# A change to a kernel

A Trainium2 kernel in raw Bass. Each change is traced through the code before it is run; then its result is given, and at the end why.

## The inputs

From the reference program:

~~~python
kernel_name = 'mk_adj_ffn_d1_adj_r2_300630'
_drawn_inputs = setup_inputs
def setup_inputs(seed: int=0):
    np.random.seed(seed)
    _w = jnp.asarray
    def _rec_inputs():
        import jax
        import jax.numpy as jnp
        _gk = jax.random.key(seed)
        x = -0.0002928 + 1 * jax.random.normal(jax.random.fold_in(_gk, 1), (64, 128, 128), jnp.float32)
        _a = jax.random.bernoulli(jax.random.fold_in(_gk, 2), 0.0625, (64, 128, 128))
        adj = _a.astype(jnp.int32)
        return (x, adj)
    x, adj = _rec_inputs()
    def _L0_gnn_setup():
        import jax, jax.numpy as jnp
        import numpy as np
        NEG_INF = -9000000000000000.0
        ALPHA = 0.2
        key = jax.random.key(seed)
        k1, k2, k3, k4 = jax.random.split(key, 4)
        B, N, Fin, Fout = (8, 1024, 128, 128)
        h = jax.random.normal(k1, (B, N, Fin), dtype=jnp.float32)
        adj = jax.random.randint(k2, (B, N, N), 0, 2, dtype=jnp.int32)
        W = jax.random.normal(k3, (Fin, Fout), dtype=jnp.float32) * 0.05
        a = jax.random.normal(k4, (2 * Fout, 1), dtype=jnp.float32) * 0.05
        return {'h': h, 'adj': adj, 'W': W, 'a': a}
    _L0_gnn_all = _L0_gnn_setup()
    _L0_gnn_in = {k: v for k, v in _L0_gnn_all.items() if k in ('W', 'a')}
    del _L0_gnn_all
    def _L0_ffn_setup():
        import jax, jax.numpy as jnp
        import numpy as np
        B, T, D, H, E = (16, 2048, 128, 256, 8)
        key = jax.random.key(seed)
        ks = jax.random.split(key, 5)
        x = jax.random.normal(ks[0], (B, T, D), dtype=jnp.float32)
        gate_w = jax.random.normal(ks[1], (D, E), dtype=jnp.float32) * 0.02
        gate_b = jnp.zeros((E,), dtype=jnp.float32)
        W1 = jax.random.normal(ks[2], (E, D, H), dtype=jnp.float32) * 0.02
        b1 = jnp.zeros((E, H), dtype=jnp.float32)
        W2 = jax.random.normal(ks[3], (E, H, D), dtype=jnp.float32) * 0.02
        b2 = jnp.zeros((E, D), dtype=jnp.float32)
        return {'x': x, 'gate_w': gate_w, 'gate_b': gate_b, 'W1': W1, 'b1': b1, 'W2': W2, 'b2': b2}
    _L0_ffn_all = _L0_ffn_setup()
    _L0_ffn_in = {k: v for k, v in _L0_ffn_all.items() if k in ('gate_w', 'gate_b', 'W1', 'b1', 'W2', 'b2')}
    del _L0_ffn_all
    return {'x': x, 'adj': adj, 'L0_gnn_W': _L0_gnn_in['W'], 'L0_gnn_a': _L0_gnn_in['a'], 'L0_ffn_gate_w': _L0_ffn_in['gate_w'], 'L0_ffn_gate_b': _L0_ffn_in['gate_b'], 'L0_ffn_W1': _L0_ffn_in['W1'], 'L0_ffn_b1': _L0_ffn_in['b1'], 'L0_ffn_W2': _L0_ffn_in['W2'], 'L0_ffn_b2': _L0_ffn_in['b2']}
def setup_inputs(seed=0):
    import zlib
    import numpy as np
    out = dict(_drawn_inputs(seed))
    spreads = {'L0_ffn_gate_b': (0.0, 0.49), 'L0_ffn_b1': (0.0, 0.8), 'L0_ffn_b2': (0.0, 0.365)}
    factors = {'L0_ffn_gate_w': 2.783, 'L0_ffn_W1': 6.515, 'L0_ffn_W2': 5.918}
    for name, (base, spread) in spreads.items():
        noise = np.random.default_rng([zlib.crc32(name.encode()), seed]).standard_normal(out[name].shape)
        drawn = base * np.exp(spread * noise) if base else spread * noise
        out[name] = jnp.asarray(drawn.astype(out[name].dtype))
    for name, factor in factors.items():
        out[name] = (out[name] * factor).astype(out[name].dtype)
    return out
~~~

## The kernel

This version passes the check below. Parts that the changes do not touch are left out, as marked.

~~~python
from contextlib import ExitStack
import concourse.bass as bass
from concourse import mybir
F32 = mybir.dt.float32
F32R = mybir.dt.float32r
BF16 = mybir.dt.bfloat16
I32 = mybir.dt.int32
ALU = mybir.AluOpType
ACT = mybir.ActivationFunctionType
AX_X = mybir.AxisListType.X
P = 128
GB = 8
E = 8
HC = 2
NC = E * (E - 1) // 2
REGION = 64 * P
NT = 64
NU = 2 * NT + NC - 1
LATE = NC
UP = 160
AHEAD = 6
WORDS = UP // 2
WE = P + 8 + 2 + 8
WK = P + 8 + 2
SHIFT, RSTD, CW, TOK = P, P + 1, P + 2, P + 2 + E
ROW = TOK + 1
ROW_STEP = 144
B1 = HC * P
W2C = B1 + HC
B2C = W2C + HC * P
WCOLS = B2C + P
XR = 24
WR = 8
HR = 4
XN = 4
ABSENT = -1000.0
XA = 4
XS = 6
TF = 128
FIELD = TF * E
WORD_MAX = ((E - 1) * TF + NT) * FIELD + NT * E + E - 1
HALF_MASK = -(2.0 ** 52)
SLOPE = 0.2
XB = 5
WB = 3
BOUNDED = "a word of the table holds two tiles (0 to 64) and two experts (0 to 7), a field each"
EPS = 1e-5
def build(nc, x, adj, W, a, gate_w, gate_b, W1, b1, W2, b2, out, sorted_rows):
    NG = x.shape[0] // GB
    N_GRAPHS = x.shape[0]
    x_v = x.rearrange("(i g) n d -> i n g d", g=GB)
    adj_v = adj.rearrange("(i g) n m -> i n g m", g=GB)
    out_v = out.rearrange("g n d -> (g n) d")
    with ExitStack() as ctx:
        def sb(name, shape, dt=F32):
            return ctx.enter_context(nc.sbuf_tensor(name, shape, dt))
        def sem(name):
            return ctx.enter_context(nc.semaphore(name))
        wh_ps = ctx.enter_context(nc.psum_tensor("wh_ps", [P, 3, 512], F32))
        at_ps = ctx.enter_context(nc.psum_tensor("at_ps", [P, 3, 512], F32))
        q_ps = ctx.enter_context(nc.psum_tensor("q_ps", [P, 1024], F32))
        ident = sb("ident", [P, P])
        mask_diag = sb("mask_diag", [P, P], BF16)
        mask_rows = sb("mask_rows", [32, P], BF16)
        ones_bf = sb("ones_bf", [P, 512], BF16)
        earlier = sb("earlier", [P, P], BF16)
        selector_raw = sb("selector_raw", [32, 2 * GB, P])
        selector = sb("selector", [32, 2 * GB, P], F32R)
        place_i = sb("place_i", [P, E], I32)
        place = sb("place", [P, E])
        class_i = sb("class_i", [P, NC], I32)
        class_no = sb("class_no", [P, NC])
        region_i = sb("region_i", [P, NC], I32)
        region = sb("region", [P, NC])
        first_i = sb("first_i", [P, NC], I32)
        pair = sb("pair", [P, 2, NC])
        expert_no = sb("expert_no", [P, E])
        member = sb("member", [P, 2, E, NC])
        lower = sb("lower", [P, E, E])
        slot_i = sb("slot_i", [P, NT], I32)
        slot_no = sb("slot_no", [P, NT])
        unit_i = sb("unit_i", [P, UP], I32)
        unit_no = sb("unit_no", [P, UP])
        value_cols = sb("value_cols", [P, 2, E + 1], BF16)
        part_i = sb("part_i", [P, 1], I32)
        part = sb("part", [P, 1])
        minus_half = sb("minus_half", [P, 2 * GB])
        half_col = sb("half_col", [P, 1])
        centre = sb("centre", [P, P])
        w_raw = sb("w_raw", [P, P])
        wT = sb("wT", [P, P])
        gate_raw = sb("gate_raw", [P, E])
        gate_a = sb("gate_a", [P, E + 2])
        w_ext = sb("w_ext", [P, WE])
        gb_row = sb("gb_row", [P, E])
        b1_rows = sb("b1_rows", [E * HC, P])
        b2_raw = sb("b2_raw", [65, E, P])
        b2_part = sb("b2_part", [65, E, P], BF16)
        b2_rest = sb("b2_rest", [65, E, P])
        experts = sb("experts", [P, E, WCOLS])
        unit_w = sb("unit_w", [P, WR, W2C])
        unit_x = sb("unit_x", [P, XS, P])
        xnT = sb("xnT", [P, NT + 1, P])
        xin = xnT[:, 1:1 + XB * GB, :].rearrange("n (b g) d -> n b g d", g=GB)
        adj_sb = sb("adj_sb", [P, 2, GB * P], I32)
        mask = sb("mask", [P, 2, GB * P], BF16)
        bn = sb("bn", [P, 2 * GB, 6])
        stat = sb("stat", [P, 6, 2 * GB])
        minus_mean = sb("minus_mean", [P, GB, 2])
        rstd = sb("rstd", [P, 2, 2 * GB])
        bn_start = sb("bn_start", [P, 4, GB, 6])
        stat_start = sb("stat_start", [P, 5, GB])
        rstd_start = sb("rstd_start", [P, 4, GB])
        xT = sb("xT", [P, GB, P])
        wh = sb("wh", [P, WB, GB, WK + 1])
        x_gate = sb("x_gate", [P, N_GRAPHS, E])
        s_cols = sb("s_cols", [P, 2, 2, GB], F32R)
        s_rows = sb("s_rows", [32, P], F32R)
        scores = sb("scores", [P, GB * P])
        lrelu = sb("lrelu", [P, GB * P])
        less_max = sb("less_max", [P, GB])
        probs = sb("probs", [P, GB, P])
        probsT = sb("probsT", [P, GB, P])
        rowinv = sb("rowinv", [P, GB])
        rows = sb("rows", [P, N_GRAPHS + 1, ROW_STEP])
        logits = sb("logits", [P, N_GRAPHS, E])
        r_exp = sb("r_exp", [P, GB, E])
        key = sb("key", [P, GB, E])
        top = sb("top", [P, GB, E])
        key2 = sb("key2", [P, GB, E])
        top2 = sb("top2", [P, GB, E])
        weight = sb("weight", [P, GB, E])
        small = sb("small", [P, 16, GB])
        chosen = sb("chosen", [P, GB + 1, NC], BF16)
        rank = sb("rank", [P, 2, GB + 1, NC])
        slot = sb("slot", [P, GB, NC])
        pos_f = sb("pos_f", [P, GB])
        pos = sb("pos", [P, N_GRAPHS], I32)
        count = sb("count", [P, NC])
        cum = sb("cum", [P, 2, NC])
        before = sb("before", [P, NC])
        skip = sb("skip", [P, NC])
        passed = sb("passed", [P, 16, NC])
        row_f = sb("row_f", [P, 16])
        row_of = sb("row_of", [P, NT], I32)
        bounds = sb("bounds", [P, 2])
        until = sb("until", [P, NC])
        here = sb("here", [P, NC])
        here_e = sb("here_e", [P, E, NC])
        used = sb("used", [P, E])
        used_before = sb("used_before", [P, E, E])
        place_in = sb("place_in", [P, E])
        used_total = sb("used_total", [P, 1], BF16)
        unit_at = sb("unit_at", [P, E])
        units = sb("units", [P, E, UP], BF16)
        odd_units = sb("odd_units", [1, WORDS])
        table = sb("table", [1, WORDS], I32)
        xn = sb("xn", [P, XN, P])
        hid = sb("hid", [P, HR, HC, P])
        consts = sem("consts")
        x_loaded = [sem(f"x_loaded{k}") for k in range(XB)]
        adj_loaded = [sem(f"adj_loaded{k}") for k in range(2)]
        gnn_loaded = sem("gnn_loaded")
        gb_loaded = sem("gb_loaded")
        experts_loaded = sem("experts_loaded")
        b2_loaded = sem("b2_loaded")
        centre_ready = sem("centre_ready")
        filled = sem("filled")
        setup_pe = sem("setup_pe")
        setup_act = sem("setup_act")
        b2_step = sem("b2_step")
        start_step = sem("start_step")
        ln_step = sem("ln_step")
        rstd_start_ready = sem("rstd_start_ready")
        rstd_ready = sem("rstd_ready")
        mask_ready = sem("mask_ready")
        xT_done = sem("xT_done")
        xT_ready = sem("xT_ready")
# ... lines 179 to 206 left out
        xn_ready = sem("xn_ready")
        xnT_done = sem("xnT_done")
        xnT_ready = sem("xnT_ready")
        unit_ready = sem("unit_ready")
        up_done = sem("up_done")
        hid_ready = sem("hid_ready")
        down_done = sem("down_done")
        o_added = sem("o_added")
        o_stored = sem("o_stored")
        LS = 4
        LN = 4
        RT = 20
        PL = 3
        def bank(ps, g):
            return ps[:, g // 3, :], g % 3
        def expert_in(word, k):
            return within(word >> 17 if k == 0 else word & (E - 1), E - 1)
        def tile_times(word, k, size):
            if k == 0:
                return within((word & ((TF - 1) * FIELD)) // 64 * (size * 64 // FIELD), NT * size)
            return within((word & ((TF - 1) * E)) * (size // E), NT * size)
        def of_unit(ps, n, width):
            return ps[:, n // 2 % 3, n % 2 * width:(n % 2 + 1) * width]
        def pair_end(n):
            return min(n // 2 * 2 + 2, NU)
        def within(value, most):
            return nc.s_assert_within(value, 0, most, skip_runtime_bounds_check_because=BOUNDED)
        block = ctx.enter_context(nc.Block())
        @block.sync
        def _(sp):
            def load_x(g):
                if g >= XB:
                    sp.wait_ge(x1_ready, g - XB + 1)
                sp.dma_start(xin[:, g % XB, :, :], x_v[g]).then_inc(x_loaded[g % XB], 16)
            def load_adj(g):
                if g >= 2:
                    sp.wait_ge(mask_ready, g - 1)
                sp.dma_start(adj_sb[:, g % 2, :].rearrange("n (g m) -> n g m", g=GB), adj_v[g])\
                    .then_inc(adj_loaded[g % 2], 16)
            load_x(0)
            sp.dma_start(w_raw[:, :], W).then_inc(gnn_loaded, 16)
            sp.dma_start(gate_raw[:, :], gate_w).then_inc(gnn_loaded, 16)
            sp.dma_start(gate_a[:, E:E + 1], a[0:P, :]).then_inc(gnn_loaded, 16)
            sp.dma_start(gate_a[:, E + 1:E + 2], a[P:2 * P, :]).then_inc(gnn_loaded, 16)
            sp.dma_start(b1_rows[:, :], b1.rearrange("e (c p) -> (e c) p", c=HC)).then_inc(gnn_loaded, 16)
            load_adj(0)
            load_x(1)
            load_adj(1)
            load_x(2)
            sp.dma_start(gb_row[:, :], gate_b.rearrange("(o e) -> o e", o=1).broadcast_to([P, E])).then_inc(gb_loaded, 16)
            sp.dma_start(experts[:, :, 0:B1], W1.rearrange("e d h -> d e h")).then_inc(experts_loaded, 16)
            w2_v = W2.rearrange("e (c p) d -> c p e d", c=HC)
            for c in range(HC):
                sp.dma_start(experts[:, :, W2C + c * P:W2C + (c + 1) * P], w2_v[c]).then_inc(experts_loaded, 16)
            b2_v = b2.rearrange("(o e) d -> o e d", o=1)
            sp.wait_ge(filled, 2)
            for k in range(3):
                sp.dma_start(b2_raw[32 * k:32 * k + 1, :, :], b2_v).then_inc(b2_loaded, 16)
            load_x(3)
            load_x(4)
            for g in range(2, NG):
                load_adj(g)
                if g + 3 < NG:
                    load_x(g + 3)
            sp.wait_ge(o_stored, 16 * NT)
        @block.gpsimd
        def _(pool):
            def rstd_of_start(g):
                pool.wait_ge(start_step, LS * g + LS)
                nc.gpsimd.tensor_tensor(rstd_start[:, g, :], stat_start[:, 4, :], minus_half[:, 0:GB], ALU.pow)\
                    .then_inc(rstd_start_ready, 1)
# ... lines 278 to 303 left out
            for hi in range(2, E + 1):
# ... lines 305 to 307 left out
                nc.gpsimd.memset(pair[:, 0, at:at + n], float(E - hi))
                nc.gpsimd.iota(class_i[:, at:at + n], pattern=[[1 if rising else -1, n]],
                               base=at if rising else at + n - 1, channel_multiplier=0)
                nc.gpsimd.iota(first_i[:, at:at + n], pattern=[[-1 if rising else 1, n]],
                               base=E - 1 if rising else E - n, channel_multiplier=0).then_inc(consts, 1)
            pool.wait_ge(consts, 13)
            nc.gpsimd.tensor_copy(place[:, :], place_i[:, :])
# ... lines 315 to 318 left out
            def sort_rows(first, last):
                for t in range(first, last):
                    nc.gpsimd.indirect_dma_start(
                        out=sorted_rows, out_offset=bass.IndirectOffsetOnAxis(ap=pos[:, t:t + 1], axis=0),
                        in_=rows[:, t + 1, 0:ROW], in_offset=None).then_inc(rows_sorted, 16)
            def rstd_of(i):
                w = GB if i + 4 >= NG else 2 * GB
                pool.wait_ge(ln_step, LN * i + LN)
                if i >= 2:
                    pool.wait_ge(wh_ready, min(i + 3, NG))
                nc.gpsimd.tensor_tensor(rstd[:, i % 2, 0:w], stat[:, 5, 0:w], minus_half[:, 0:w], ALU.pow)\
                    .then_inc(rstd_ready, 1)
# ... lines 331 to 350 left out
            def store_tile(q):
                pool.wait_ge(o_added, min(2 * q + LATE + 1, NU))
                nc.gpsimd.indirect_dma_start(
                    out=out_v, out_offset=bass.IndirectOffsetOnAxis(ap=rows[:, q + 1, TOK:TOK + 1].bitcast(I32), axis=0),
                    in_=rows[:, q + 1, 0:P], in_offset=None).then_inc(o_stored, 16)
# ... lines 356 to 358 left out
            for q in range(NT):
                load_tile(q)
                if q >= first_store and (q - first_store) % 2 == 1:
                    store_tile(stored)
                    stored += 1
# ... lines 364 to 366 left out
        def _(act):
            def make_mask(g):
                act.wait_ge(adj_loaded[g % 2], 16 * (g // 2) + 16)
                if g >= 2:
                    act.wait_ge(scores_done, 2 * (g - 1))
                nc.scalar.activation(mask[:, g % 2, :], adj_sb[:, g % 2, :], ACT.Sign, bias=half_col[:, :], scale=-1.0)\
                    .then_inc(mask_ready, 1)
            def copy_xT(g, h):
                act.wait_ge(xT_done, 2 * g + h + 1)
                if g >= 1:
                    act.wait_ge(wh_done, g)
                nc.scalar.activation(xT[:, 4 * h:4 * h + 4, :].rearrange("d g n -> d (g n)"), q_ps[:, h * 512:(h + 1) * 512],
                                     ACT.Copy).then_inc(xT_ready, 1)
            def copy_wh(g):
                act.wait_ge(wh_done, g + 1)
                if g < 4:
                    act.wait_ge(rstd_start_ready, g + 1)
                    by = rstd_start[:, g, :]
                else:
                    act.wait_ge(rstd_ready, g - 3)
                    by = rstd[:, g % 2, GB:2 * GB]
# ... lines 388 to 399 left out
            def copy_s(g):
                act.wait_ge(s_done, g + 1)
                if g >= 1:
                    act.wait_ge(scores_done, 2 * g)
                nc.scalar.activation(s_rows[:, :], q_ps[0:32, 0:P], ACT.Copy).then_inc(s_ready, 1)
            def copy_scores(g, h):
                act.wait_ge(scores_done, 2 * g + h + 1)
                if g >= 1:
                    act.wait_ge(lrelu_ready, 2 * (g - 1) + h + 1)
                nc.scalar.activation(scores[:, h * 512:(h + 1) * 512], q_ps[:, h * 512:(h + 1) * 512], ACT.Copy)\
                    .then_inc(scores_copied, 1)
# ... lines 411 to 420 left out
            def copy_probsT(g, h):
                act.wait_ge(probsT_done, 2 * g + h + 1)
                if g >= 1 and h == 0:
                    act.wait_ge(attn_done, 3 * g)
                nc.scalar.activation(probsT[:, 4 * h:4 * h + 4, :].rearrange("m g n -> m (g n)"),
                                     q_ps[:, h * 512:(h + 1) * 512], ACT.Copy).then_inc(probsT_ready, 1)
            def exp_router(g):
                act.wait_ge(router_step, RT * g + 5)
                nc.scalar.activation(r_exp[:, :, :], logits[:, g * GB:(g + 1) * GB, :], ACT.Exp).then_inc(router_exp, 1)
            def copy_rank(g):
                act.wait_ge(rank_done, g + 1)
                if g >= 2:
                    act.wait_ge(place_step, PL * (g - 1))
                nc.scalar.activation(rank[:, g % 2, :, :].rearrange("n g c -> n (g c)"), q_ps[:, 0:(GB + 1) * NC], ACT.Copy)\
                    .then_inc(rank_ready, 1)
# ... lines 436 to 455 left out
            for i in range(NG):
                if 1 <= i and i + 1 < NG:
                    copy_s(i + 1)
                exp(i)
                if 1 <= i and i + 1 < NG:
                    copy_scores(i + 1, 0)
                    copy_scores(i + 1, 1)
# ... lines 463 to 485 left out
            def gelu(n):
                act.wait_ge(up_done, pair_end(n))
                if n >= HR:
                    act.wait_ge(down_done, n - HR + 1)
                for c in range(HC):
                    last = nc.scalar.activation(hid[:, n % HR, c, :], of_unit(wh_ps, n, HC * P)[:, c * P:(c + 1) * P], ACT.Gelu,
                                                bias=unit_w[:, n % WR, B1 + c:B1 + c + 1])
                last.then_inc(hid_ready, 1)
            def normalise(q):
                act.wait_ge(tile_loaded[q % XR], 16 * (q // XR) + 16)
                if q >= XN:
                    act.wait_ge(xnT_done, q - XN + 1)
                t = rows[:, q + 1, :]
                nc.scalar.activation(xn[:, q % XN, :], t[:, 0:P], ACT.Identity, bias=t[:, SHIFT:SHIFT + 1],
                                     scale=t[:, RSTD:RSTD + 1]).then_inc(xn_ready, 1)
            def copy_xnT(q):
                act.wait_ge(xnT_done, q + 1)
                nc.scalar.activation(xnT[:, q + 1, :], q_ps[:, (q % 2) * 512:(q % 2) * 512 + P], ACT.Copy)\
                    .then_inc(xnT_ready, 1)
            for q in range(5):
                normalise(q)
                if q >= 2:
                    copy_xnT(q - 2)
            for n in range(NU):
                gelu(n)
                if n % 2 == 1:
# ... lines 512 to 516 left out
        def _(dve):
# ... lines 518 to 545 left out
            def leaky(g, h):
                cols = slice(h * 512, (h + 1) * 512)
                dve.wait_ge(scores_copied, 2 * g + h + 1)
                if g >= 1:
                    dve.wait_ge(exp_ready, 2 * (g - 1) + h + 1)
                nc.vector.scalar_tensor_tensor(out=lrelu[:, cols], in0=scores[:, cols], scalar=SLOPE, in1=scores[:, cols],
                                               op0=ALU.mult, op1=ALU.max).then_inc(lrelu_ready, 1)
            def row_max(g, h):
                dve.wait_ge(lrelu_ready, 2 * g + h + 1)
                nc.vector.tensor_reduce(less_max[:, 4 * h:4 * h + 4],
                                        lrelu[:, h * 512:(h + 1) * 512].rearrange("n (g m) -> n g m", g=4), AX_X, ALU.max,
                                        negate=True).then_inc(max_ready, 1)
            def softmax_shift(g):
                leaky(g, 0)
                leaky(g, 1)
                row_max(g, 0)
                row_max(g, 1)
            def row_sums(g, b):
                n = 3 if b < 2 else 2
                dve.wait_ge(attn_done, 3 * g + b + 1)
                nc.vector.reciprocal(rowinv[:, 3 * b:3 * b + n],
                                     at_ps[:, b, 0:n * (WK + 1)].rearrange("n (k c) -> n k c", k=n)[:, :, WK])\
                    .then_inc(rowinv_ready, 1)
# ... lines 569 to 586 left out
            def of_x1(i, k):
                if k == 0:
                    dve.wait_ge(x1_ready, i + 1)
                last = nc.vector.bn_stats(bn[:, k, :], rows[:, 1 + i * GB + k, 0:P])
                if k == GB - 1 and i + 4 >= NG:
                    last.then_inc(ln_step, 1)
            def of_x(i, k):
                g = i + 4
                if k == 0:
                    dve.wait_ge(x_loaded[g % XB], 16 * (g // XB) + 16)
                last = nc.vector.bn_stats(bn[:, GB + k, :], xin[:, g % XB, k, :])
                if k == GB - 1:
                    last.then_inc(ln_step, 1)
            def norms(i):
                w = GB if i + 4 >= NG else 2 * GB
                if i >= 1:
                    dve.wait_ge(rstd_ready, i)
# ... lines 604 to 619 left out
            def over_e(t):
                return t[:, :, None].broadcast_to([P, GB, E])
            def of(t, g):
                return t[:, g * GB:(g + 1) * GB]
            def step(g, n):
                dve.wait_ge(router_step, RT * g + n)
# ... lines 626 to 632 left out
            def gate_scale(g):
                step(g, 1)
                nc.vector.tensor_tensor(of(logits, g), of(logits, g), over_e(rstd[:, g % 2, 0:GB]), ALU.mult)\
                    .then_inc(router_step, 1)
            def gate_bias(g):
                step(g, 2)
                nc.vector.tensor_tensor(of(logits, g), of(logits, g), gb_row[:, None, :].broadcast_to([P, GB, E]), ALU.add)\
                    .then_inc(router_step, 1)
            def gate_max(g):
                step(g, 3)
                nc.vector.tensor_reduce(m1, of(logits, g), AX_X, ALU.max).then_inc(router_step, 1)
            def gate_shift(g):
                step(g, 4)
                nc.vector.tensor_tensor(of(logits, g), of(logits, g), over_e(m1), ALU.subtract).then_inc(router_step, 1)
            def first_keys(g):
                step(g, 5)
                nc.vector.scalar_tensor_tensor(out=kk, in0=of(logits, g), scalar=0.0, in1=places, op0=ALU.is_ge, op1=ALU.mult)\
                    .then_inc(router_step, 1)
            def first_place(g):
                step(g, 6)
                nc.vector.tensor_reduce(k1, kk, AX_X, ALU.max).then_inc(router_step, 1)
            def first_is(g):
                step(g, 7)
                nc.vector.tensor_tensor(tt, places, over_e(k1), ALU.is_equal).then_inc(router_step, 1)
            def exp_total(g):
                dve.wait_ge(router_exp, g + 1)
                nc.vector.tensor_reduce(total, ex, AX_X, ALU.add).then_inc(router_step, 1)
            def others(g):
                step(g, 9)
                nc.vector.scalar_tensor_tensor(out=kk, in0=tt, scalar=-2.0, in1=ex, op0=ALU.mult, op1=ALU.add)
                nc.vector.reciprocal(p1, total).then_inc(router_step, 1)
            def second_max(g):
                step(g, 10)
                nc.vector.tensor_reduce(e2, kk, AX_X, ALU.max).then_inc(router_step, 1)
            def second_is(g):
                step(g, 11)
                nc.vector.tensor_tensor(kk2, kk, over_e(e2), ALU.is_ge).then_inc(router_step, 1)
            def second_keys(g):
                step(g, 12)
                nc.vector.tensor_tensor(kk2, kk2, places, ALU.mult)
                nc.vector.tensor_tensor(ww, ex, over_e(p1), ALU.mult).then_inc(router_step, 1)
            def second_place(g):
                step(g, 13)
                nc.vector.tensor_reduce(k2, kk2, AX_X, ALU.max).then_inc(router_step, 1)
            def pair_order(g):
                step(g, 14)
                nc.vector.tensor_tensor(hi, k1, k2, ALU.max)
                nc.vector.tensor_tensor(lo, k1, k2, ALU.min)
                nc.vector.tensor_tensor(tt2, places, over_e(k2), ALU.is_equal).then_inc(router_step, 1)
            def pair_sides(g):
                step(g, 15)
                nc.vector.scalar_tensor_tensor(out=tri, in0=hi, scalar=-3.0, in1=hi, op0=ALU.add, op1=ALU.mult)
                nc.vector.tensor_tensor(tt2, tt2, tt, ALU.add).then_inc(router_step, 1)
            def pair_class(g):
                step(g, 16)
                nc.vector.scalar_tensor_tensor(out=cls, in0=tri, scalar=0.5, in1=lo, op0=ALU.mult, op1=ALU.add)\
                    .then_inc(router_step, 1)
                nc.vector.tensor_tensor(rows[:, 1 + g * GB:1 + (g + 1) * GB, CW:CW + E], tt2, ww, ALU.mult)\
                    .then_inc(router_step, 1)
            def pair_chosen(g):
                step(g, 18)
                nc.vector.tensor_tensor(chosen[:, 0:GB, :], class_no[:, None, :].broadcast_to([P, GB, NC]),
                                        cls[:, :, None].broadcast_to([P, GB, NC]), ALU.is_equal).then_inc(router_step, 2)
            def slots(g):
                dve.wait_ge(rank_ready, g + 1)
                nc.vector.tensor_tensor(slot[:, :, :], rank[:, g % 2, 0:GB, :], chosen[:, 0:GB, :], ALU.mult)\
                    .then_inc(place_step, 1)
            def sum_slots(g):
                dve.wait_ge(place_step, PL * g + 1)
                nc.vector.tensor_reduce(pos_f[:, :], slot[:, :, :], AX_X, ALU.add).then_inc(place_step, 1)
            def store_slots(g):
                dve.wait_ge(place_step, PL * g + 2)
                nc.vector.tensor_copy(pos[:, g * GB:(g + 1) * GB], pos_f[:, :]).then_inc(place_step, 1)
# ... lines 706 to 779 left out
            for i in range(NG):
                if i == 0:
                    for b in range(3):
                        row_sums(0, b)
                        for k in range(3 * b, min(3 * b + 3, GB)):
                            x1(0, k)
                    gates(0)
# ... lines 787 to 795 left out
                    split_s(2)
                else:
                    rows_and_first(i)
                    if i + 1 < NG:
# ... lines 800 to 810 left out
                    nc.vector.tensor_tensor(b2_rest[:, :, :], b2_raw[:, :, :], b2_part[:, :, :], ALU.subtract)\
                        .then_inc(b2_step, 1)
                    dve.wait_ge(b2_step, 3)
                    nc.vector.tensor_copy(b2_part[:, :, :], b2_rest[:, :, :]).then_inc(b2_step, 1)
                    dve.wait_ge(b2_step, 4)
                    nc.vector.tensor_copy(experts[32:33, :, B2C:WCOLS], b2_part[32:33, :, :])
                    nc.vector.tensor_tensor(b2_raw[:, :, :], b2_rest[:, :, :], b2_part[:, :, :], ALU.subtract)\
                        .then_inc(b2_step, 1)
                    dve.wait_ge(b2_step, 5)
                    nc.vector.tensor_copy(experts[64:65, :, B2C:WCOLS], b2_raw[64:65, :, :]).then_inc(b2_step, 1)
            slots(NG - 2)
            sum_slots(NG - 2)
            store_slots(NG - 2)
            gate_sum(NG - 1)
            gate_scale(NG - 1)
            gate_bias(NG - 1)
            gate_max(NG - 1)
            gate_shift(NG - 1)
            first_keys(NG - 1)
            first_place(NG - 1)
            first_is(NG - 1)
            exp_total(NG - 1)
            others(NG - 1)
            second_max(NG - 1)
            second_is(NG - 1)
            second_keys(NG - 1)
            second_place(NG - 1)
            pair_order(NG - 1)
            pair_sides(NG - 1)
            pair_class(NG - 1)
            pair_chosen(NG - 1)
            slots(NG - 1)
            sum_slots(NG - 1)
            store_slots(NG - 1)
            base = rank[:, (NG - 1) % 2, GB, :]
            def table_wait(n):
                dve.wait_ge(table_step, n)
            nc.vector.tensor_tensor(cum[:, 0, :], base, region[:, :], ALU.subtract)
            nc.vector.tensor_copy(slot_no[:, :], slot_i[:, :])
            nc.vector.tensor_copy(unit_no[:, :], unit_i[:, :])
            nc.vector.tensor_scalar(expert_no[:, :], place[:, :], -1.0, float(E), ALU.mult, ALU.add)
            nc.vector.tensor_scalar(value_cols[:, 0, E:E + 1], part[:, :], 1.0, None, ALU.add)
            nc.vector.tensor_scalar(value_cols[:, 1, E:E + 1], part[:, :], float(E), float(E), ALU.mult, ALU.add)
            nc.vector.tensor_scalar(bounds[:, 0:1], part[:, :], float(P), None, ALU.mult)
            nc.vector.tensor_scalar(bounds[:, 1:2], part[:, :], float(P), float(P), ALU.mult, ALU.add).then_inc(table_step, 1)
            table_wait(1)
            nc.vector.tensor_scalar(value_cols[:, 0, 0:E], expert_no[:, :], float(TF), None, ALU.mult)
            nc.vector.tensor_copy(value_cols[:, 1, 0:E], expert_no[:, :])
            nc.vector.tensor_tensor(lower[:, :, :], expert_no[:, None, :].broadcast_to([P, E, E]),
                                    expert_no[:, :, None].broadcast_to([P, E, E]), ALU.is_lt)
            for k in range(2):
                nc.vector.tensor_tensor(member[:, k, :, :], pair[:, None, k, :].broadcast_to([P, E, NC]),
                                        expert_no[:, :, None].broadcast_to([P, E, NC]), ALU.is_equal)
            nc.vector.tensor_scalar(skip[:, :], cum[:, 0, :], -1.0, float(REGION), ALU.mult, ALU.add).then_inc(table_step, 1)
            k = 0
            for step in (1, 2, 4, 8, 16):
                table_wait(2 + k)
                nc.vector.tensor_copy(cum[:, (k + 1) % 2, 0:step], cum[:, k % 2, 0:step])
                nc.vector.tensor_tensor(cum[:, (k + 1) % 2, step:NC], cum[:, k % 2, step:NC], cum[:, k % 2, 0:NC - step],
                                        ALU.add).then_inc(table_step, 1)
                k += 1
            after = cum[:, k % 2, :]
            table_wait(7)
            def find_rows(c):
                if c >= 1:
                    dve.wait_ge(rows_known, c)
                at = slot_no[:, 16 * c:16 * c + 16]
                nc.vector.tensor_tensor(passed[:, :, :], at[:, :, None].broadcast_to([P, 16, NC]),
                                        after[:, None, :].broadcast_to([P, 16, NC]), ALU.is_ge).then_inc(table_step, 1)
                table_wait(3 * c + 8)
                nc.vector.tensor_tensor(passed[:, :, :], passed[:, :, :], skip[:, None, :].broadcast_to([P, 16, NC]),
                                        ALU.mult).then_inc(table_step, 1)
                table_wait(3 * c + 9)
                nc.vector.tensor_reduce(row_f[:, :], passed[:, :, :], AX_X, ALU.add).then_inc(table_step, 1)
                table_wait(3 * c + 10)
                nc.vector.tensor_tensor(row_of[:, 16 * c:16 * c + 16], at, row_f[:, :], ALU.add).then_inc(rows_known, 1)
            for c in range(4):
                find_rows(c)
            nc.vector.tensor_tensor(before[:, :], after, skip[:, :], ALU.add)
            nc.vector.tensor_scalar(until[:, :], after, bounds[:, 1:2], None, ALU.min)
            nc.vector.tensor_tensor(member[:, 0, :, :], member[:, 0, :, :], member[:, 1, :, :], ALU.add)\
                .then_inc(table_step, 1)
            table_wait(20)
            nc.vector.tensor_scalar(before[:, :], before[:, :], -float(REGION), bounds[:, 0:1], ALU.add, ALU.max)\
                .then_inc(table_step, 1)
            table_wait(21)
            nc.vector.tensor_tensor(here[:, :], before[:, :], until[:, :], ALU.is_lt).then_inc(table_step, 1)
            table_wait(22)
            nc.vector.tensor_tensor(here_e[:, :, :], member[:, 0, :, :], here[:, None, :].broadcast_to([P, E, NC]), ALU.mult)\
                .then_inc(table_step, 1)
            table_wait(23)
            nc.vector.tensor_reduce(used[:, :], here_e[:, :, :], AX_X, ALU.max).then_inc(table_step, 1)
            table_wait(24)
            with nc.allow_low_precision("a count of experts, 8 at most"):
                nc.vector.tensor_reduce(used_total[:, :], used[:, :], AX_X, ALU.add).then_inc(table_step, 1)
            nc.vector.tensor_tensor(used_before[:, :, :], lower[:, :, :], used[:, None, :].broadcast_to([P, E, E]), ALU.mult)\
                .then_inc(table_step, 1)
            table_wait(26)
            nc.vector.tensor_reduce(place_in[:, :], used_before[:, :, :], AX_X, ALU.add).then_inc(table_step, 1)
            table_wait(27)
            nc.vector.scalar_tensor_tensor(out=place_in[:, :], in0=used[:, :], scalar=ABSENT, in1=place_in[:, :],
                                           op0=ALU.mult, op1=ALU.add).then_inc(table_step, 1)
            table_wait(28)
            dve.wait_ge(starts_done, 1)
            nc.vector.tensor_tensor(unit_at[:, :], place_in[:, :], wh_ps[:, 2, 0:1].broadcast_to([P, E]), ALU.add)\
                .then_inc(table_step, 1)
            table_wait(29)
            nc.vector.tensor_tensor(units[:, :, :], unit_no[:, None, :].broadcast_to([P, E, UP]),
                                    unit_at[:, :, None].broadcast_to([P, E, UP]), ALU.is_equal).then_inc(table_step, 1)
            dve.wait_ge(table_done, 1)
            nc.vector.tensor_copy(odd_units[0:1, :], wh_ps[0:1, 1, 0:WORDS]).then_inc(table_step, 1)
            table_wait(31)
            nc.vector.scalar_tensor_tensor(out=table[0:1, :], in0=wh_ps[0:1, 0, 0:WORDS], scalar=float(FIELD),
                                           in1=odd_units[0:1, :], op0=ALU.mult, op1=ALU.add).then_inc(table_ready, 1)
            rows_flat = rows[:, :, :].rearrange("n t w -> n (t w)")
            xnT_flat = xnT[:, :, :].rearrange("n t w -> n (t w)")
            def copy_weights(n, e):
                nc.vector.tensor_copy(unit_w[:, n % WR, :], experts[:, bass.ds(e, 1), 0:W2C]).then_inc(unit_ready, 1)
            def load_word(j):
                return nc.values_load(table[0:1, j:j + 1], engines=[mybir.EngineType.DVE], min_val=0, max_val=WORD_MAX,
                                      skip_runtime_bounds_check_because=BOUNDED)
            def copy_x(n, word):
                at = tile_times(word, n % 2, P)
                dve.wait_ge(xnT_ready, min(n // 2 + 1, NT))
                nc.vector.tensor_copy(unit_x[:, n % XS, :], xnT_flat[:, bass.ds(at, P)]).then_inc(unit_ready, 1)
            def combine(n, word):
                at = tile_times(word, n % 2, ROW_STEP)
                e = expert_in(word, n % 2)
                dve.wait_ge(down_done, pair_end(n))
                if n >= 1:
                    dve.wait_ge(o_added, n)
                o = rows_flat[:, bass.ds(at, P)]
                nc.vector.scalar_tensor_tensor(out=o, in0=of_unit(at_ps, n, P), scalar=rows_flat[:, bass.ds(at + e + CW, 1)],
                                               in1=o, op0=ALU.mult, op1=ALU.add).then_inc(o_added, 1)
            dve.wait_ge(table_ready, 1)
            dve.wait_ge(setup_act, 3)
            dve.wait_ge(experts_loaded, 48)
            words = [load_word(j) for j in range(AHEAD // 2 + 1)]
            for n in range(AHEAD):
                copy_weights(n, expert_in(words[n // 2], n % 2))
            for n in range(XA):
                copy_x(n, words[n // 2])
            for j in range((NU + 1) // 2):
                n = 2 * j
                for k in range(2):
                    if n + k + AHEAD < NU:
                        copy_weights(n + k + AHEAD, expert_in(words[j + AHEAD // 2], k))
                    if n + k + XA < NU:
                        copy_x(n + k + XA, words[j + XA // 2])
                if n + 2 + AHEAD < NU:
                    words.append(load_word(j + 1 + AHEAD // 2))
                for k in range(2):
                    if n + k < NU:
                        combine(n + k, words[j])
        @block.tensor
        def _(pe):
            def keep_busy(count):
                for _ in range(count):
                    nc.tensor.matmul(q_ps[:, 0:512], ones_bf[:, 0:P], ones_bf[:, :], start=True, stop=True)
            pe.wait_ge(filled, 1)
            keep_busy(10)
            pe.wait_ge(centre_ready, 1)
            pe.wait_ge(gnn_loaded, 80)
            nc.tensor.matmul(wh_ps[:, 0, 0:P], centre[:, :], w_raw[:, :], start=True, stop=True)
            nc.tensor.matmul(wh_ps[:, 0, P:2 * P], w_raw[:, :], centre[:, :], start=True, stop=True).then_inc(setup_pe, 1)
            nc.tensor.matmul(wh_ps[:, 0, 2 * P:2 * P + E], centre[:, :], gate_raw[:, :], start=True, stop=True)\
                .then_inc(setup_pe, 1)
            nc.tensor.transpose(wh_ps[:, 1, 16:16 + E * HC], b1_rows[:, :], ident[0:E * HC, 0:E * HC])
            pe.wait_ge(setup_act, 1)
            nc.tensor.matmul(wh_ps[:, 1, 0:E + 2], wT[:, :], gate_a[:, :], start=True, stop=True).then_inc(setup_pe, 1)
            def turn_x(g):
                pe.wait_ge(x_loaded[g % XB], 16 * (g // XB) + 16)
                for h in range(2):
                    if g == 1:
                        pe.wait_ge(scores_copied, 1 + h)
                    elif g == 2:
                        pe.wait_ge(scores_copied, 3 + h)
                    elif g == 3:
                        pe.wait_ge(xT_ready, 5 + h)
                    elif g >= 4:
                        pe.wait_ge(probsT_ready, 2 * (g - 3) + 1 + h)
                        if g >= 5 and h == 0:
                            pe.wait_ge(rank_ready, g - 4)
                    for k in range(4 * h, 4 * h + 4):
                        last = nc.tensor.transpose(q_ps[:, k * P:(k + 1) * P], xin[:, g % XB, k, :], ident[:, :])
                    last.then_inc(xT_done, 1)
            def project(g):
                if g >= 1:
                    pe.wait_ge(wh_ready, g)
                else:
                    pe.wait_ge(setup_act, 3)
                for k in range(GB):
                    if k % 4 == 0:
                        pe.wait_ge(xT_ready, 2 * g + 1 + k // 4)
                    dst, o = bank(wh_ps, k)
                    last = nc.tensor.matmul(dst[:, o * WE:(o + 1) * WE], xT[:, k, :], w_ext[:, :], start=True, stop=True)
                last.then_inc(wh_done, 1)
            def score(g):
                pe.wait_ge(split_step, 2 * g + 2)
                if g == 0:
                    pe.wait_ge(consts, 6)
                if g == 0:
                    pe.wait_ge(xT_ready, 2)
                elif g == 1:
                    pe.wait_ge(probsT_ready, 2)
                elif g + 1 < NG:
                    pe.wait_ge(xT_ready, 2 * (g + 2))
                else:
                    pe.wait_ge(probsT_ready, 2 * (g - 1))
                    pe.wait_ge(rank_ready, g - 3)
                nc.tensor.transpose(q_ps[0:32, 0:P], s_cols[:, :, :, :].bitcast(F32).rearrange("n h w g -> n (h w g)"),
                                    ident[:, :]).then_inc(s_done, 1)
                pe.wait_ge(s_ready, g + 1)
                pe.wait_ge(mask_ready, g + 1)
                for h in range(2):
                    cols = slice(h * 512, (h + 1) * 512)
                    nc.tensor.matmul(q_ps[:, cols], mask_rows[:, :], ones_bf[0:32, :], start=True, stop=False)
                    nc.tensor.matmul(q_ps[:, cols], mask_diag[:, :], mask[:, g % 2, cols], start=False, stop=False)
                    nc.tensor.matmul(q_ps[:, cols], s_rows[:, :],
                                     selector[:, h * 4:(h + 1) * 4, :].rearrange("k g m -> k (g m)"), start=False, stop=False)
                    for k in range(h * 4, (h + 1) * 4):
                        last = nc.tensor.matmul(q_ps[:, k * P:(k + 1) * P], selector[:, GB + k, :], s_rows[:, :],
                                                start=False, stop=(k % 4 == 3))
                    last.then_inc(scores_done, 1)
            def attend(g):
                for h in range(2):
                    pe.wait_ge(exp_ready, 2 * g + 1 + h)
                    if g == 0:
                        pe.wait_ge(xT_ready, 3 + h)
                    else:
                        pe.wait_ge(scores_copied, 2 * min(g + 1, NG - 1) + 1 + h)
                    for k in range(4 * h, 4 * h + 4):
                        last = nc.tensor.transpose(q_ps[:, k * P:(k + 1) * P], probs[:, k, :], ident[:, :])
                    last.then_inc(probsT_done, 1)
                if g >= 1:
                    pe.wait_ge(logits_ready, g)
                for h in range(2):
                    pe.wait_ge(probsT_ready, 2 * g + 1 + h)
                    for k in range(4 * h, 4 * h + 4):
                        dst, o = bank(at_ps, k)
                        last = nc.tensor.matmul(dst[:, o * (WK + 1):(o + 1) * (WK + 1)], probsT[:, k, :], wh[:, g % WB, k, :],
                                                start=True, stop=True)
                        if k in (2, 5, 7):
                            last.then_inc(attn_done, 1)
            def count_ranks(g):
                pe.wait_ge(router_step, RT * (g + 1))
                if g >= 1:
                    pe.wait_ge(rank_ready, g)
                start_at = region if g == 0 else rank[:, (g - 1) % 2, GB, :]
                flat = chosen[:, :, :].rearrange("n g c -> n (g c)")
                nc.tensor.matmul(q_ps[:, 0:(GB + 1) * NC], earlier[:, :], flat[:, :], start=True, stop=False)
                for s in range(1, GB + 1):
                    nc.tensor.matmul(q_ps[:, s * NC:(GB + 1) * NC], ones_bf[:, 0:P], flat[:, 0:(GB + 1 - s) * NC],
                                     start=False, stop=False)
                nc.tensor.matmul(q_ps[:, 0:(GB + 1) * NC].rearrange("n (g c) -> n g c", c=NC), ident[:, :],
                                 start_at[:, None, :].broadcast_to([P, GB + 1, NC]), start=False, stop=True)\
                    .then_inc(rank_done, 1)
            turn_x(0)
            project(0)
            keep_busy(8)
            score(0)
            turn_x(1)
            project(1)
            keep_busy(8)
            for i in range(NG):
                if 1 <= i and i + 1 < NG:
                    score(i + 1)
                attend(i)
                if i == 0:
                    score(1)
                    turn_x(2)
                    project(2)
                if i >= 2:
                    count_ranks(i - 2)
                if i + 3 < NG:
                    turn_x(i + 3)
                    project(i + 3)
            count_ranks(NG - 2)
            count_ranks(NG - 1)
            pe.wait_ge(table_step, 25)
            nc.tensor.matmul(wh_ps[:, 2, 0:1], earlier[:, :], used_total[:, :], start=True, stop=True).then_inc(starts_done, 1)
            pe.wait_ge(table_step, 30)
            for odd in range(2):
                for e in range(E):
                    nc.tensor.matmul(wh_ps[0:1, odd, 0:WORDS], value_cols[:, odd, E:E + 1], units[:, e, odd:UP:2], start=(e == 0),
                                     stop=False)
                for e in range(1, E):
                    last = nc.tensor.matmul(wh_ps[0:1, odd, 0:WORDS], value_cols[:, odd, e:e + 1], units[:, e, odd:UP:2],
                                            start=False, stop=(e == E - 1))
            last.then_inc(table_done, 1)
            experts_bf = experts[:, :, :].bitcast(BF16)
            def turn(q):
                pe.wait_ge(xn_ready, q + 1)
                if q >= 2:
                    pe.wait_ge(xnT_ready, q - 1)
                nc.tensor.transpose(q_ps[:, (q % 2) * 512:(q % 2) * 512 + P], xn[:, q % XN, :], ident[:, :]).then_inc(xnT_done, 1)
            def unit_copies(n):
                if n < XA:
                    return AHEAD + n + 1
                return n + 1 + min(n - XA + 1 + AHEAD, NU)
            def up(n):
                pe.wait_ge(unit_ready, unit_copies(n))
                if n >= 6:
                    pe.wait_ge(hid_ready, pair_end(n - 6))
                for c in range(HC):
                    last = nc.tensor.matmul(of_unit(wh_ps, n, HC * P)[:, c * P:(c + 1) * P], unit_w[:, n % WR, c * P:(c + 1) * P],
                                            unit_x[:, n % XS, :], start=True, stop=True)
                last.then_inc(up_done, 1)
            def load_word(j):
                return nc.values_load(table[0:1, j:j + 1], engines=[mybir.EngineType.PE], min_val=0, max_val=WORD_MAX,
                                      skip_runtime_bounds_check_because=BOUNDED)
            def down(n, word):
                e = expert_in(word, n % 2)
                pe.wait_ge(hid_ready, n + 1)
                if n == 0:
                    pe.wait_ge(b2_step, 6)
                    pe.wait_ge(experts_loaded, 48)
                if n >= 6:
                    pe.wait_ge(o_added, pair_end(n - 6))
                b2_rows = experts_bf[0:65, bass.ds(e, 1), 2 * B2C + 1:2 * WCOLS:2]
                nc.tensor.matmul(of_unit(at_ps, n, P), ones_bf[0:65, 0:P], b2_rows, start=True, stop=False)
                for c in range(HC):
                    last = nc.tensor.matmul(of_unit(at_ps, n, P), hid[:, n % HR, c, :],
                                            experts[:, bass.ds(e, 1), W2C + c * P:W2C + (c + 1) * P],
                                            start=False, stop=(c == HC - 1))
                last.then_inc(down_done, 1)
            for q in range(3):
                turn(q)
            pe.wait_ge(table_ready, 1)
            words = [load_word(j) for j in range(2)]
            up(0)
            up(1)
            for j in range((NU + 1) // 2):
                n = 2 * j
                if j + 3 < NT:
                    turn(j + 3)
                for k in range(2, 4):
                    if n + k < NU:
                        up(n + k)
                if n + 4 < NU:
                    words.append(load_word(j + 2))
                for k in range(2):
                    if n + k < NU:
                        down(n + k, words[j])
_INS = ["x", "adj", "L0_gnn_W", "L0_gnn_a", "L0_ffn_gate_w", "L0_ffn_gate_b", "L0_ffn_W1", "L0_ffn_b1", "L0_ffn_W2",
        "L0_ffn_b2"]
def kernel(**inputs):
    import numpy as np
    import concourse.bacc as bacc
    from concourse.bass_utils import run_bass_kernel_spmd
    nc = bacc.Bacc("TRN2", target_bir_lowering=False, num_devices=1)
    arrays, args = {}, []
    for name in _INS:
        v = np.ascontiguousarray(inputs[name])
        arrays[f"in_{name}"] = v
        args.append(nc.dram_tensor(f"in_{name}", v.shape, mybir.dt.from_np(v.dtype), kind="ExternalInput").ap())
    out = nc.dram_tensor("out_x", inputs["x"].shape, F32, kind="ExternalOutput").ap()
    sorted_rows = nc.dram_tensor("sorted_rows", (NC * REGION, ROW), F32, kind="Internal").ap()
    build(nc, *args, out, sorted_rows)
    r = run_bass_kernel_spmd(nc, [arrays], core_ids=[0])
    return r.results[0]["out_x"]
~~~

## The check

Each version is built for the chip and then run in the instruction-level simulator with its race detector on. The run must end, and the outputs must be finite and agree with the reference within bounds. A version can fail by a data race, a semaphore race, a deadlock, NaN or inf, wrong values, a read of memory that it has not written, or a refusal by the build. The simulator fills memory that was never written with NaN and refuses most reads of bytes that still belong to an earlier tile.

## Change 1, to the kernel above

~~~diff
--- before.py
+++ after.py
@@ -30,12 +30,11 @@
 B2C = W2C + HC * P
 WCOLS = B2C + P
 XR = 24
-WR = 8
+WR = 7
 HR = 4
 XN = 4
 ABSENT = -1000.0
-XA = 4
-XS = 6
+XS = 7
 TF = 128
 FIELD = TF * E
 WORD_MAX = ((E - 1) * TF + NT) * FIELD + NT * E + E - 1
@@ -948,20 +947,15 @@
             words = [load_word(j) for j in range(AHEAD // 2 + 1)]
             for n in range(AHEAD):
                 copy_weights(n, expert_in(words[n // 2], n % 2))
-            for n in range(XA):
+            for n in range(AHEAD):
                 copy_x(n, words[n // 2])
-            for j in range((NU + 1) // 2):
-                n = 2 * j
-                for k in range(2):
-                    if n + k + AHEAD < NU:
-                        copy_weights(n + k + AHEAD, expert_in(words[j + AHEAD // 2], k))
-                    if n + k + XA < NU:
-                        copy_x(n + k + XA, words[j + XA // 2])
-                if n + 2 + AHEAD < NU:
-                    words.append(load_word(j + 1 + AHEAD // 2))
-                for k in range(2):
-                    if n + k < NU:
-                        combine(n + k, words[j])
+            for n in range(NU):
+                if n + AHEAD < NU:
+                    copy_weights(n + AHEAD, expert_in(words[(n + AHEAD) // 2], n % 2))
+                    copy_x(n + AHEAD, words[(n + AHEAD) // 2])
+                if n % 2 == 0 and n + 2 + AHEAD < NU:
+                    words.append(load_word((n + 2 + AHEAD) // 2))
+                combine(n, words[n // 2])
         @block.tensor
         def _(pe):
             def keep_busy(count):
@@ -1101,17 +1095,14 @@
             experts_bf = experts[:, :, :].bitcast(BF16)
             def turn(q):
                 pe.wait_ge(xn_ready, q + 1)
-                if q >= 2:
+                if 2 <= q < 5:
                     pe.wait_ge(xnT_ready, q - 1)
                 nc.tensor.transpose(q_ps[:, (q % 2) * 512:(q % 2) * 512 + P], xn[:, q % XN, :], ident[:, :]).then_inc(xnT_done, 1)
             def unit_copies(n):
-                if n < XA:
-                    return AHEAD + n + 1
-                return n + 1 + min(n - XA + 1 + AHEAD, NU)
+                return AHEAD + n + 1 if n < AHEAD else 2 * n + 2
             def up(n):
-                pe.wait_ge(unit_ready, unit_copies(n))
-                if n >= 6:
-                    pe.wait_ge(hid_ready, pair_end(n - 6))
+                if n % 2 == 0:
+                    pe.wait_ge(unit_ready, unit_copies(pair_end(n) - 1))
                 for c in range(HC):
                     last = nc.tensor.matmul(of_unit(wh_ps, n, HC * P)[:, c * P:(c + 1) * P], unit_w[:, n % WR, c * P:(c + 1) * P],
                                             unit_x[:, n % XS, :], start=True, stop=True)
@@ -1121,11 +1112,12 @@
                                       skip_runtime_bounds_check_because=BOUNDED)
             def down(n, word):
                 e = expert_in(word, n % 2)
-                pe.wait_ge(hid_ready, n + 1)
+                if n % 2 == 0:
+                    pe.wait_ge(hid_ready, pair_end(n))
                 if n == 0:
                     pe.wait_ge(b2_step, 6)
                     pe.wait_ge(experts_loaded, 48)
-                if n >= 6:
+                if n >= 6 and n % 2 == 0 and n + 2 >= NU:
                     pe.wait_ge(o_added, pair_end(n - 6))
                 b2_rows = experts_bf[0:65, bass.ds(e, 1), 2 * B2C + 1:2 * WCOLS:2]
                 nc.tensor.matmul(of_unit(at_ps, n, P), ones_bf[0:65, 0:P], b2_rows, start=True, stop=False)
~~~

### Trace

1. The diff, in order.
 - Constants: WR 8 to 7 (ring `unit_w`), XS 6 to 7 (ring `unit_x`), XA removed. NU = 2*64+28-1 = 155, AHEAD = 6.
 - DVE: the prologue copies x for units 0 to 5. The loop runs per unit: weights n+6, x n+6, perhaps a word, then `combine(n)`.
 - `turn`: the `xnT_ready` wait stays only for q = 2, 3, 4 (q_ps banks).
 - `unit_copies`: new formula for `unit_ready`.
 - `up`: one `unit_ready` wait per pair. The `hid_ready` wait (wh_ps banks) goes.
 - `down`: one `hid_ready` wait per pair. The `o_added` wait (at_ps banks) stays only for n = 154.

2. Space and names. `unit_w` loses 258*4 = 1032 bytes per partition and `unit_x` gains 512, so the total shrinks. All printed uses of XA are gone. No operand shape changes.

3. Is a word always loaded before use? The start gives words 0 to 3. Trip n=0 uses words[3], then loads word (0+8)//2 = 4. Trip n=1 uses words[3], and trip n=2 uses words[4] then loads 5. The last load is at n=146 (154 < 155), word 77. Trips n=147 and n=148 copy units 153 and 154, from words[76] and words[77]. The parity n % 2 equals (n+6) % 2, so the field is right. At most five words are live ahead, as before the change.

4. Do the `unit_ready` counts match? The prologue gives 6 weights then 6 x copies, so unit n < 6 is complete at 6+n+1. Each later unit adds two: 12+2(n-5) = 2n+2. `up(0)` waits `unit_copies(1)` = 8, `up(4)` waits 12, `up(6)` waits `unit_copies(7)` = 16, and `up(154)` waits `unit_copies(154)` = 310. The total produced is 12+149*2 = 310. The odd `up` follows the even one, whose wait covers both units of the pair. The counts are exact.

5. Can a ring of 7 be overwritten early? Trip n writes slot (n+6)%7, last held by unit n-1. Its readers are the `up(n-1)` matmuls and, for `unit_w`, the bias of `gelu(n-1)`. DVE has already executed `combine(n-1)`, which waits `dve.wait_ge(down_done, pair_end(n))` for its own unit. That `down` follows `hid_ready` for the pair, and each `gelu` follows `up_done` for the pair. Examples: n=1 writes slot 0 after down_done >= 2; n=148 writes unit 154 into slot 0, held by unit 147, after down_done >= 148. At n=0 slot 6 is fresh. The prologue writes slots 0 to 5 only. Both rings are protected.

6. Who protects wh_ps now? Pair p writes bank p%3, last read by the gelus of pair p-3, the later being gelu(2p-5). `up(2p)` is issued in trip j=p-1, after `down(2p-4)` waited hid_ready >= 2p-2, which means gelu(2p-3). For p=3: `up(6)` follows hid_ready >= 4 and needs 2. For p=77: `up(154)` follows `down(150)` with hid_ready >= 152 and needs 150. The removed wait was implied with two units to spare.

7. Does `turn(q)` for q >= 5 overwrite a q_ps bank still being copied? It needs copy_xnT(q-2). It is issued in trip j=q-3, after `down(2q-8)` waited hid_ready >= 2q-6, so gelu(2q-7) has finished. The ACT lines after `if n % 2 == 1:` are left out. The printed prologue does `copy_xnT` 0 to 2 and the PE turns j+3 per pair, which sets one copy_xnT per pair from 3 on: copy_xnT(m+3) after gelu(2m+1). With m=q-5, copy_xnT(q-2) comes after gelu(2q-9) and before gelu(2q-8). For q=5, copy_xnT(3) lies between gelu(1) and gelu(2), and hid_ready >= 4 is held. The Trainium skill's PSUM page calls the ScalarE queue strict FIFO. Completion order is also what `last.then_inc(hid_ready, 1)` uses to cover the first of its two activations. For q=63 the PE holds hid_ready >= 120 and copy_xnT(61) precedes gelu(118). Banks alternate, so copy_xnT(q-1) is in the other bank.

8. Who protects at_ps? Pair p writes bank p%3, last read by combine(2p-5). In trip j=p, `up(2p+2)` comes before `down(2p)` and waits for x of unit 2p+3, copied in DVE trip 2p-3, after combine(2p-4). DVE is strict FIFO by the same page, so combine(2p-5) is over. For p=3: `up(8)` waits 20, meaning copy_x(9) in trip 3, after combine(2); units 0 and 1 are needed. For p=76: `up(154)` waits 310, meaning copy_x(154) in trip 148, after combine(147); units 146 and 147 are needed. For p=77 no up exists, and the condition n+2 >= NU keeps o_added >= pair_end(148) = 150. The exception sits exactly where the implication ends.

9. Does waiting for gelu of both units in `down(n)` block? gelu(2p+1) needs up_done 2p+2, issued a trip earlier, and down_done 2p-2, from pairs already passed. The hid ring of 4 is still guarded by that wait. No cycle.

10. Does DVE's longer lead deadlock? copy_x(5) in the prologue needs xnT_ready 3, given by ACT's prologue after turns 0 to 2. PE then needs unit_ready 8 for `up(0)`, available at 12. Trip n=0 needs xnT_ready 4: `turn(3)` in PE trip 0 needs only xn_ready 4 and xnT_ready 2, and ACT reaches copy_xnT(3) after gelu(1), which needs up_done 2. Trip n=2m needs xnT_ready m+4, so gelu(2m+1) and `turn(m+3)`. `up(2m)` needs units copied by DVE trip 2m-5, and `turn(m+3)` follows `down(2m-1)`, which needs hid_ready 2m. All rest on earlier combines. Late trips: unit 154 needs min(78, 64) = 64 copies, and copy_xnT(63) comes after gelu(121).

11. Can the Pool queue close a cycle? `store_tile(s)` waits o_added 2s+29, so combine(2s+28), which now needs copy_x(2s+34), hence xnT tile s+17, one tile more than before, with perhaps normalise(s+19) ahead of it on ACT. Loads issued by then reach first_store+1+2s, so a first_store of 18 or more suffices. `first_store` and `load_tile` are left out, so this margin stays open but small.

12. Is data valid in copy_x and combine? Each tile takes at least two units, so unit n lies in tile n//2 at most, and `min(n // 2 + 1, NT)` covers it. `rows` for that tile was loaded before its normalise. `combine` keeps its `o_added` wait for read-after-write on `rows`.

13. Weighing. Every removed wait is implied by another held wait at the first, middle and last trips. The riskiest access is `down(2p)` into at_ps without `o_added`, closed by `pe.wait_ge(unit_ready, unit_copies(pair_end(n) - 1))` of `up(2p+2)`, since that copy follows combine(2p-4). The residual doubt is the unprinted ACT and Pool lines. The forecast is a pass.

Verdict before the run: it passes the check (chance of passing: 88 in 100).

### Result

The version passed the check. It also gave the right result on a Trainium2 chip.

## Why change 1 passed

A near version failed with a data race:

~~~text
PsumBankConflict: PSUM bank conflict (core 0): Activation READ(q_ps) and the earlier PE WRITE(q_ps) both use PSUM bank 6, partitions 0-31, and nothing orders them: the earlier instruction is PE instruction #521 and engine Activation is only synchronized with PE instructions through #519.
Prior Instruction I-9921 :  PE Matmult wait:S[xn_ready]>=3 out=[dt.float32@q_ps_set:[[1024, 128], [1, 128]]] in=[dt.float32@ident_set:[[128, 128], [1, 128]], dt.float32@xn_set+256:[[512, 128], [1, 128]]] start_tensor_calc=True stop_tensor_calc=True is_transpose=True tile_size=(128, 128) tile_position=(0, 0)  update:S[xnT_done]++1
[cut]
~~~

From that version to this one:

~~~diff
--- before.py
+++ after.py
@@ -1096,4 +1096,6 @@
             def turn(q):
                 pe.wait_ge(xn_ready, q + 1)
+                if 2 <= q < 5:
+                    pe.wait_ge(xnT_ready, q - 1)
                 nc.tensor.transpose(q_ps[:, (q % 2) * 512:(q % 2) * 512 + P], xn[:, q % XN, :], ident[:, :]).then_inc(xnT_done, 1)
             def unit_copies(n):
~~~

`turn(q)` overwrites the half of `q_ps` that `copy_xnT(q-2)` reads. The code fixes this reuse. The Trainium skill's page on PSUM makes two engines on one bank and quadrant an error, so an ordering is needed.

In the near version `turn` waited only on `xn_ready`. The message names the PE write with `wait:S[xn_ready]>=3`, which is `turn(2)`, against an Activation read of bank 6. The reader is likely `copy_xnT(0)`: Activation was ordered only through PE instruction #519, and the write is #521. The restored lines `if 2 <= q < 5:` and `pe.wait_ge(xnT_ready, q - 1)` make `turn(2)` wait for that copy.

`turn(3)` also needs its wait. It is issued in trip 0, before any `down`, and the earlier `up(0)` waits for `unit_ready` 8, which reaches only `copy_x(1)` and so `xnT_ready` 1, not 2. `turn(4)` already follows `down(0)`, whose `hid_ready` 2 comes after `copy_xnT(2)` on Activation.

From q = 5 the ordering comes from `pe.wait_ge(hid_ready, pair_end(n))` in `down(2q-8)`: it holds `hid_ready` 2q-6. With one `copy_xnT` per pair, which the partly omitted Activation loop must supply, the needed copy lies before `gelu(2q-8)`.

The trace in hindsight. The forecast was right. Steps 6 to 8 decided it, by showing which held wait replaces each removed one; for `turn`, step 7 covered q of 5 and above. The trace never tested why the wait remains for q = 2, 3 and 4, the place where the near version broke; step 1 listed that range, and step 10 used the wait of `turn(3)` only to look for a deadlock. Step 7 inferred the rate of `copy_xnT` from omitted Activation lines, and step 11 left `first_store` and `load_tile` open. The pass settles for these inputs that the Pool, Activation and DVE queues do not block each other, and the checker found no unordered access from q = 5 on.

To carry over. When a bank-reuse wait is kept only for the first trips, find for each trip the other wait that implies it, and check that the kept range covers every early trip issued before that other wait takes hold.
